# A change to a kernel

A Trainium2 kernel in Tile for eight cores. Each change is traced through the code before it is run; then its result is given, and at the end why.

## The inputs

From the reference program:

~~~python
kernel_name = 'mk_xattn_ffn_d1_seqx_r4_61f9c6'
~~~

The reference program's inputs, by name, type and shape, before any split over the cores:

~~~text
x: bfloat16 [4, 1024, 256]
ctx_1024: bfloat16 [4, 77, 256]
L0_xattn_Wq: bfloat16 [256, 256]
L0_xattn_bq: bfloat16 [256]
L0_xattn_Wk: bfloat16 [256, 256]
L0_xattn_bk: bfloat16 [256]
L0_xattn_Wv: bfloat16 [256, 256]
L0_xattn_bv: bfloat16 [256]
L0_xattn_Wo: bfloat16 [256, 256]
L0_xattn_bo: bfloat16 [256]
L0_ffn_w_fc: bfloat16 [1024, 256]
L0_ffn_b_fc: bfloat16 [1024]
L0_ffn_w_proj: bfloat16 [256, 1024]
L0_ffn_b_proj: bfloat16 [256]
~~~

## The kernel

This version passes the check below.

~~~python
import numpy as np
import ml_dtypes
from concourse import mybir
from concourse.kernels.custom_comms.mesh import tile_mesh_allgather_device
DT = mybir.dt
ALU = mybir.AluOpType
ACTF = mybir.ActivationFunctionType
AX = mybir.AxisListType
BF, F16, F32, I32 = DT.bfloat16, DT.float16, DT.float32, DT.int32
GROUPS = [list(range(8))]
NK = 77
GH = [6, 6, 4]
GOFF = [0, 512, 1024]
NT = 11
def tile_info():
    info = []
    for j in range(NT):
        g = min(j // 4, 2)
        c = j * 128 - GOFF[g]
        h0 = sum(GH[:g]) + c // NK
        info.append((g, c, min(h0, 13)))
    return info
INFO = tile_info()
def constants():
    p = np.arange(128)
    cb = np.zeros((128, 7, 160), np.float32)
    cb[p, 0, p] = 1.0
    cb[p, 1, 28 + p % 4] = -1.0
    cb[p, 1, 60 + p % 4] = -1.0
    cb[p, 2, 4 + p // 32] = -1.0
    cb[p, 2, 36 + p // 32] = -1.0
    cb[3, 3, :] = 1.0
    cb[4, 4, 64] = 1.0
    cb[5, 5, 64] = 1.0
    cb[2, 6, :] = 1.0
    ch = np.zeros((128, 176), np.float32)
    ch[p, p] = 1.0
    for j, (g, c, hb) in enumerate(INFO):
        f = c + p
        head = np.where(f < GH[g] * NK, sum(GH[:g]) + f // NK, -1)
        for i in range(3):
            ch[:, 128 + 3 * j + i] = head == hb + i
    for hl in range(6):
        ch[:96, 161 + hl] = p[:96] // 16 == hl
    kr = np.zeros((32, 1408), np.float32)
    for g in range(3):
        for hl in range(GH[g]):
            kr[sum(GH[:g]) + hl, GOFF[g] + hl * NK:GOFF[g] + (hl + 1) * NK] = 1.0
    return cb.astype(ml_dtypes.bfloat16), ch.astype(np.float16), kr.astype(np.float16)
def input_shard_spec():
    eight = ("core_a", "core_b", "hbm")
    return {
        "x": (("core_a", "core_b"), "hbm", None),
        "ctx_1024": (("core_a", "core_b"), None, None),
        "L0_ffn_w_fc": (eight, None),
        "L0_ffn_b_fc": (eight,),
        "L0_ffn_w_proj": (None, eight),
    }
class Event:
    def __init__(self):
        self.time = None
class Thread:
    def __init__(self, gen, prio, ready):
        self.gen, self.prio, self.ready, self.last = gen, prio, ready, None
        self.req, self.value, self.done = None, None, Event()
class Planner:
    HOP = 180
    SAME = 130
    def __init__(self, banks):
        self.free = {e: 0 for e in ("PE", "DVE", "ACT", "POOL", "SP")}
        self.banks = banks
        self.at = {(i, h): 0 for i in range(len(banks)) for h in range(2)}
        self.threads = []
    def spawn(self, gen, prio=0, ready=0):
        th = Thread(gen, prio, ready)
        self.threads.append(th)
        self.step(th)
        return th.done
    def step(self, th):
        while True:
            try:
                req = th.gen.send(th.value)
            except StopIteration:
                th.done.time = th.ready
                self.threads.remove(th)
                return
            th.value = None
            if req[0] == "free":
                for key in req[1][1]:
                    self.at[key] = th.ready
            elif req[0] == "set":
                req[1].time = th.ready
            elif req[0] == "at":
                th.ready = max(th.ready, req[1])
            elif req[0] == "spawn":
                th.value = [self.spawn(g, req[1], th.ready) for g in req[2]]
            else:
                th.req = req
                return
    def candidate(self, th):
        kind = th.req[0]
        if kind == "wait":
            if any(e.time is None for e in th.req[1:]):
                return None
            return max([th.ready] + [e.time for e in th.req[1:]])
        if kind == "bank":
            pick = self.pick(th.req[1])
            if pick is None:
                return None
            return max(th.ready, pick[0])
        lat = 0
        if th.last is not None and not (th.last == kind == "PE"):
            lat = self.SAME if th.last == kind else self.HOP
        return max(th.ready + lat, self.free[kind])
    def pick(self, n):
        best = None
        for i in range(len(self.banks)):
            a, b = self.at[(i, 0)], self.at[(i, 1)]
            if n == 2:
                opts = [(max(a, b), 0, [(i, 0), (i, 1)])] if a is not None and b is not None else []
            else:
                opts = []
                for h, t, o in ((0, a, b), (1, b, a)):
                    if t is not None:
                        opts.append((t, 0 if o is None else 1, [(i, h)]))
            for o in opts:
                if best is None or o[:2] < best[:2]:
                    best = o
        return best
    def run(self):
        while self.threads:
            best = None
            for th in self.threads:
                t = self.candidate(th)
                if t is not None:
                    key = (t + th.prio, th.prio)
                    if best is None or key < best[0]:
                        best = (key, t, th)
            assert best is not None, "planner stuck"
            _, t, th = best
            kind = th.req[0]
            if kind == "wait":
                th.ready, th.last = t, "X"
            elif kind == "bank":
                _, _, keys = self.pick(th.req[1])
                for k in keys:
                    self.at[k] = None
                i, h = keys[0]
                ap = self.banks[i][2] if len(keys) == 2 else self.banks[i][h]
                th.ready = t
                th.value = (ap, keys)
            else:
                th.ready = t + th.req[1]
                self.free[kind] = th.ready
                th.last = kind
            self.step(th)
def kernel(tc, ins, outs):
    nc = tc.nc
    cbn, chn, krn = constants()
    cbd = nc.inline_tensor(cbn, name="cbd")
    chd = nc.inline_tensor(chn, name="chd")
    krd = nc.inline_tensor(krn, name="krd")
    with (
        tc.sbuf_pool(name="const", bufs=1) as cp,
        tc.psum_pool(name="banks", bufs=1) as pp,
        tc.manual_schedule(),
    ):
        body(tc, ins, outs[0], cp, pp, cbd, chd, krd)
def body(tc, ins, out, cp, pp, cbd, chd, krd):
    nc = tc.nc
    V, S, P, T, Y = nc.vector, nc.scalar, nc.gpsimd, nc.tensor, nc.sync
    banks = []
    for i in range(4):
        pr = pp.tile([128, 1024], F32, name="pair%d" % i)
        banks.append((pr[:, 0:512], pr[:, 512:1024], pr[:]))
    pl = Planner(banks)
    def bc(ap2, k):
        return ap2.unsqueeze(2).to_broadcast([ap2.shape[0], ap2.shape[1], k])
    def vw(bank, dt, n):
        ap = bank[0]
        if dt != F32:
            ap = ap.bitcast(dt)
        return ap[:, 0:n]
    def tile(shape, dt, name):
        return cp.tile(shape, dt, name=name)
    cb = tile([128, 7, 160], BF, "cb")
    cid = tile([128, 160], BF, "cid")
    ch = tile([128, 176], F16, "ch")
    xt = tile([128, 4, 256], BF, "xt")
    ctxn = tile([NK, 256], BF, "ctxn")
    wraw = tile([128, 512], BF, "wraw")
    wnat = {nm: tile([128, 2, 256], BF, "nat" + nm) for nm in ("Wk", "Wq", "Wv", "Wo")}
    browA = tile([128, 288], BF, "browA")
    browB = tile([128, 256], BF, "browB")
    browC = tile([128, 256], BF, "browC")
    kb = tile([128, 1408], F16, "kb")
    def wload(eng, nm):
        eng.dma_start(out=wnat[nm][:], in_=ins["L0_xattn_" + nm][:, :].rearrange("(m p) k -> p m k", p=128))
    def bload(eng, br, i, key, n):
        eng.dma_start(out=br[i:i + 1, 0:n], in_=ins[key][:].unsqueeze(0))
    V.memset(browA[:], 0.0)
    V.memset(browB[:], 0.0)
    V.memset(browC[:], 0.0)
    Y.dma_start(out=xt[:], in_=ins["x"][:, :, :].rearrange("b (p t) d -> p (b t) d", t=4))
    S.dma_start(out=cid[:], in_=cbd[:, 0, :])
    bload(P, browA, 0, "L0_xattn_bq", 256)
    bload(P, browA, 1, "L0_xattn_bk", 256)
    wload(Y, "Wk")
    S.dma_start(out=ctxn[:], in_=ins["ctx_1024"][:, :, :].rearrange("b s d -> (b s) d"))
    wload(Y, "Wq")
    S.dma_start(out=ch[:], in_=chd[:, :])
    bload(P, browB, 2, "L0_xattn_bv", 256)
    bload(P, browB, 3, "L0_xattn_bo", 256)
    Y.dma_start(out=kb[96:128, :], in_=krd[:, :])
    Y.dma_start(out=wraw[:, 0:256], in_=ins["L0_ffn_w_fc"][:, :])
    Y.dma_start(out=wraw[:, 256:512].rearrange("p (m k) -> p m k", m=2),
                in_=ins["L0_ffn_w_proj"][:, :].rearrange("(m p) k -> p m k", p=128))
    Y.dma_start(out=cb[:, 1:7, :], in_=cbd[:, 1:7, :])
    wload(Y, "Wv")
    wload(Y, "Wo")
    bload(Y, browC, 5, "L0_ffn_b_fc", 128)
    bload(Y, browC, 4, "L0_ffn_b_proj", 256)
    idb = cid[:, 0:128]
    idh = ch[:, 0:128]
    vm = ch[:, 128:161].rearrange("p (j i) -> p j i", i=3)
    mk = ch[0:96, 161:167]
    wqT = tile([128, 2, 3, 128], BF, "wqT")
    V.memset(wqT[:], 0.0)
    bcol = tile([128, 6], F32, "bcol")
    V.memset(bcol[:], 0.0)
    nhalf = tile([128, 4], F32, "nhalf")
    V.memset(nhalf[:], -0.5)
    V.memset(kb[0:96, :], 0.0)
    nmx = [tile([128, 128], F16, "nmx%d" % t) for t in range(4)]
    for t in range(4):
        V.memset(nmx[t][:], 0.0)
    cx = [tile([128, 128], BF, "cx%d" % t) for t in range(4)]
    chid = [tile([128, 128], BF, "chid%d" % t) for t in range(4)]
    cw = tile([128, 64], BF, "cw")
    for c in cx:
        V.memset(c[:], 0.0)
        V.memset(c[:, 64:65], 1.0)
    vb0 = tile([128, 16, 17], F16, "vb0")
    V.memset(vb0[:], 0.0)
    for c in chid:
        P.memset(c[:], 0.0)
        P.memset(c[:, 64:65], 1.0)
    pl.free.update(DVE=2600, ACT=3700, POOL=4700, SP=7000)
    ev = {}
    def E(*key):
        return ev.setdefault(key, Event())
    def pow2c(amax, n, c, name, c0=0, width=64):
        e2 = tile([128, n], I32, name)
        yield ("DVE", 80)
        V.tensor_scalar(e2[:], amax.bitcast(I32), 0x7F800000, None, ALU.bitwise_and)
        yield ("DVE", 85)
        V.tensor_scalar(c[:, 0:64].rearrange("p (r b) -> p r b", r=2)[:, :, c0:c0 + n],
                        e2[:].bitcast(F32).unsqueeze(1).to_broadcast([128, 2, n]), 2.0 ** -126, 24.0, ALU.max, ALU.mult)
    mv = [tile([128, 2, 2], F32, "l1mv%d" % h) for h in range(2)]
    rs = [tile([128, 2], F32, "l1rs%d" % h) for h in range(2)]
    xnT = [tile([128, 2, 2, 128], F16, "xnT%d" % h) for h in range(2)]
    qt = tile([128, 3, 512], F16, "qt")
    def norm1(hf):
        yield ("at", 2750)
        st = tile([128, 2, 6], F32, "l1st%d" % hf)
        yield ("DVE", 820)
        for i in range(2):
            V.bn_stats(st[:, i, :], xt[:, 2 * hf + i, :])
        for i in range(2):
            V.bn_aggr(mv[hf][:, i, :], st[:, i, :])
        yield ("DVE", 70)
        V.tensor_scalar(rs[hf][:], mv[hf][:, :, 1], 1e-5, None, ALU.add)
        yield ("POOL", 664)
        P.tensor_tensor(rs[hf][:], rs[hf][:], nhalf[:, 0:2], ALU.pow)
        done = yield ("spawn", -400, [norm1x(hf, i) for i in range(2)])
        yield ("wait", *done)
        yield ("set", E("xn", hf))
    def norm1x(hf, i):
        xn = tile([128, 256], F16, "xn%d%d" % (hf, i))
        yield ("DVE", 256)
        V.tensor_scalar(xn[:], xt[:, 2 * hf + i, :], mv[hf][:, i, 0:1], rs[hf][:, i:i + 1], ALU.subtract, ALU.mult)
        b = yield ("bank", 1)
        ps = vw(b, F16, 256).rearrange("p (k r) -> p k r", k=2)
        yield ("PE", 210)
        for k in range(2):
            T.transpose(ps[:, k, :], xn[:, k * 128:(k + 1) * 128], idh)
        yield ("ACT", 264)
        S.copy(xnT[hf][:, :, i, :], ps[:])
        yield ("free", b)
    wT = {}
    def wtrans(nm, at):
        yield ("at", at)
        b = yield ("bank", 1)
        ps = vw(b, BF, 512).rearrange("p (k n) -> p k n", k=2)
        yield ("PE", 430)
        for m in range(2):
            for k in range(2):
                T.transpose(ps[:, k, m * 128:(m + 1) * 128], wnat[nm][:, m, k * 128:(k + 1) * 128], idb)
        if nm == "Wq":
            yield ("ACT", 530)
            S.copy(wqT[:, :, 0:2, 0:96], ps[:, :, 0:192].rearrange("p k (g c) -> p k g c", g=2))
            S.copy(wqT[:, :, 2, 0:64], ps[:, :, 192:256])
        else:
            w = tile([128, 2, 256], BF, "T" + nm)
            yield ("ACT", 478)
            S.copy(w[:], ps[:])
            wT[nm] = w
        yield ("free", b)
        yield ("set", E(nm))
    ctxT = tile([128, 2, 256], BF, "ctxT")
    def ctxtr():
        yield ("at", 3900)
        b = yield ("bank", 1)
        ps = vw(b, BF, 2 * (NK + 1)).rearrange("p (k n) -> p k n", k=2)
        yield ("PE", 150)
        for k in range(2):
            T.transpose(ps[:, k, 0:NK], ctxn[:, k * 128:(k + 1) * 128], idb[0:NK, 0:NK])
        yield ("DVE", 400)
        for k in range(2):
            V.tensor_copy(ctxT[:, k, 0:3 * NK].rearrange("p (r n) -> p r n", r=3), ps[:, k, 0:NK].unsqueeze(1).to_broadcast([128, 3, NK]))
        yield ("free", b)
        yield ("set", E("ctx"))
    def bcols():
        yield ("at", 4300)
        b = yield ("bank", 1)
        ps = vw(b, F32, 18).rearrange("p (g i) -> p g i", g=3)[0:96]
        yield ("PE", 30)
        for g in range(3):
            T.matmul(ps[:, g, :], browA[:, 96 * g:96 * g + 96], idb[:, 0:6], start=True, stop=True)
        yield ("DVE", 135)
        V.tensor_scalar(bcol[0:96, 0:3], ps[:, :, 0], 0.25, None, ALU.mult)
        V.tensor_copy(bcol[0:96, 3:6], ps[:, :, 1])
        yield ("free", b)
        yield ("set", E("bcol"))
    def keys(g):
        yield ("wait", E("Wk"), E("ctx"), E("bcol"))
        m = GH[g] * 16
        b = yield ("bank", 1)
        ps = vw(b, F32, NK)
        yield ("PE", 130)
        for k in range(2):
            T.matmul(ps[0:m, :], wT["Wk"][:, k, 96 * g:96 * g + m], ctxT[:, k, 0:NK], start=k == 0, stop=k == 1)
        yield ("DVE", 65 + GH[g] * 91)
        V.scalar_tensor_tensor(kb[0:m, GOFF[g]:GOFF[g] + GH[g] * NK].rearrange("p (h k) -> p h k", k=NK),
                               ps[0:m, :].unsqueeze(1).to_broadcast([m, GH[g], NK]), bcol[0:m, 3 + g:4 + g],
                               bc(mk[0:m, 0:GH[g]], NK), ALU.add, ALU.mult)
        yield ("free", b)
        yield ("set", E("k", g))
    def queries(hf):
        yield ("wait", E("xn", hf), E("Wq"), E("bcol"))
        done = yield ("spawn", -400, [query(hf, g) for g in range(3)])
        yield ("wait", *done)
        yield ("set", E("q", hf))
    def query(hf, g):
        b = yield ("bank", 1)
        ps = vw(b, F32, 256)
        yield ("PE", 300)
        for k in range(2):
            T.matmul(ps, wqT[:, k, g, :], xnT[hf][:, k, :, :], start=k == 0, stop=k == 1)
        yield ("ACT", 358)
        S.activation(qt[:, g, 256 * hf:256 * hf + 256], ps, ACTF.Identity, bias=bcol[:, g:g + 1], scale=0.25)
        yield ("free", b)
    def maxima(t):
        yield ("wait", E("q", t // 2), E("k", 0), E("k", 1), E("k", 2))
        b = yield ("bank", 2)
        ps = b[0].rearrange("p (g n) -> p g n", g=2)
        yield ("PE", 560)
        for g in range(2):
            T.matmul(ps[:, g, 0:462], qt[:, g, t * 128:(t + 1) * 128], kb[:, GOFF[g]:GOFF[g] + 462], start=True, stop=True)
        yield ("DVE", 1027)
        V.tensor_reduce(nmx[t][:, 96:108].rearrange("p (g h) -> p g h", g=2),
                        ps[:, :, 0:462].rearrange("p g (h k) -> p g h k", k=NK), AX.X, ALU.max, negate=True)
        yield ("free", b)
        yield ("wait", E("max2", t))
        b = yield ("bank", 1)
        ps = vw(b, F16, 128)
        yield ("PE", 107)
        T.transpose(ps, nmx[t][:], idh)
        yield ("DVE", 265)
        V.tensor_copy(qt[96:128, :, t * 128:(t + 1) * 128], ps[96:128, :].unsqueeze(1).to_broadcast([32, 3, 128]))
        yield ("free", b)
        yield ("set", E("m", t))
    def maxima2(t):
        yield ("wait", E("q", t // 2), E("k", 2))
        b = yield ("bank", 1)
        ps = vw(b, F32, 308)
        yield ("PE", 185)
        T.matmul(ps, qt[:, 2, t * 128:(t + 1) * 128], kb[:, GOFF[2]:GOFF[2] + 308], start=True, stop=True)
        yield ("DVE", 385)
        V.tensor_reduce(nmx[t][:, 108:112], ps.rearrange("p (h k) -> p h k", k=NK), AX.X, ALU.max, negate=True)
        yield ("free", b)
        yield ("set", E("max2", t))
    pt = tile([128, NT, 512], F16, "pt")
    def exps(hf):
        yield ("wait", E("m", 2 * hf), E("m", 2 * hf + 1))
        done = yield ("spawn", -200, [expq(hf, j0) for j0 in (0, 4, 8)])
        yield ("wait", *done)
        yield ("set", E("e", hf))
    def expq(hf, j0):
        n = min(4, NT - j0)
        b = yield ("bank", 2)
        ps = b[0].rearrange("p (j r) -> p j r", j=4)
        yield ("PE", 150 * n)
        for j in range(j0, j0 + n):
            T.matmul(ps[:, j - j0, :], kb[:, 128 * j:128 * j + 128], qt[:, INFO[j][0], 256 * hf:256 * hf + 256], start=True, stop=True)
        yield ("ACT", 50 + 214 * n)
        S.activation(pt[:, j0:j0 + n, 256 * hf:256 * hf + 256], ps[:, 0:n, :], ACTF.Exp)
        yield ("free", b)
    mine = tile([128, 640], BF, "mine")
    every = tile([128, 8, 640], BF, "every")
    def weights():
        yield ("at", 5300)
        wam = tile([128, 16], F32, "wam")
        yield ("DVE", 602)
        V.tensor_reduce(wam[:], wraw[:].rearrange("p (b k) -> p b k", k=32), AX.X, ALU.max, apply_absolute_value=True)
        yield from pow2c(wam[:], 16, cw, "ew")
        wc = cw[:, 0:16]
        wy = tile([128, 512], BF, "wy")
        wz = tile([128, 512], BF, "wz")
        yield ("POOL", 1000)
        P.tensor_tensor(wy[:].rearrange("p (b k) -> p b k", k=32), wraw[:].rearrange("p (b k) -> p b k", k=32), bc(wc, 32), ALU.add)
        yield ("POOL", 1330)
        P.tensor_tensor(wz[:, 0:256].rearrange("p (b k) -> p b k", k=32), wy[:, 0:256].rearrange("p (b k) -> p b k", k=32),
                        bc(wc[:, 0:8], 32), ALU.subtract)
        for m in range(2):
            P.tensor_tensor(wz[:, 256 + 128 * m:384 + 128 * m].rearrange("p (k b) -> p b k", b=4),
                            wy[:, 256 + 128 * m:384 + 128 * m].rearrange("p (b k) -> p b k", k=32),
                            bc(wc[:, 8 + 4 * m:12 + 4 * m], 32), ALU.subtract)
        b = yield ("bank", 1)
        ps = vw(b, BF, 512)
        yield ("PE", 430)
        for i in range(4):
            T.transpose(ps[:, i * 128:(i + 1) * 128], wz[:, i * 128:(i + 1) * 128], idb)
        yield ("ACT", 528)
        S.copy(mine[:, 0:256], ps[:, 0:256])
        S.copy(mine[:, 384:640], ps[:, 256:512])
        yield ("free", b)
        yield ("at", 7800)
        b = yield ("bank", 1)
        ps = vw(b, F32, 128)
        yield ("PE", 300)
        for k in range(2):
            T.matmul(ps, cb[:, 2, 4 - 4 * k:132 - 4 * k], mine[:, 128 * k:128 * k + 128], start=k == 0, stop=False)
        T.matmul(ps, cb[:, 5, 0:128], browC[:, 0:128], start=False, stop=True)
        yield ("ACT", 158)
        S.copy(mine[:, 256:384], ps)
        yield ("DVE", 202)
        V.tensor_tensor(mine[32:64, 256:384], ps[32:64, :], mine[32:64, 256:384], ALU.subtract)
        yield ("free", b)
        yield ("POOL", 6000)
        tile_mesh_allgather_device(tc, every[:], mine[:], "R P f -> S P R f", replica_groups=GROUPS)
        yield ("set", E("every"))
    vb = tile([128, NT, 3, 17], F16, "vb")
    def values():
        yield ("POOL", 151)
        P.tensor_copy(vb[:, :, :, 16], vm)
        yield ("wait", E("Wv"), E("ctx"))
        done = yield ("spawn", 300, [value(j0, n) for j0, n in ((0, 6), (6, 5))])
        yield ("wait", done[0])
        yield ("POOL", 166)
        P.tensor_copy(vb0[:, 0:3, :], vb[:, 0, :, :])
        yield ("wait", *done)
        yield ("set", E("vb"))
    def value(j0, n):
        b = yield ("bank", 1)
        ps = vw(b, F32, 288).rearrange("p (j i d) -> p j i d", j=6, i=3)
        yield ("PE", 120 * n)
        for j in range(j0, j0 + n):
            g, c, hb = INFO[j]
            for k in range(2):
                T.matmul(ps[:, j - j0, :, :], ctxT[:, k, c % NK:c % NK + 128], wT["Wv"][:, k, hb * 16:hb * 16 + 48], start=k == 0, stop=False)
            T.matmul(ps[:, j - j0, :, :], cb[:, 6, 0:128], browB[:, hb * 16:hb * 16 + 48], start=False, stop=True)
        yield ("DVE", 370)
        V.tensor_tensor(vb[:, j0:j0 + n, :, 0:16].rearrange("p j i d -> p (j i) d"), ps[:, 0:n].rearrange("p j i d -> p (j i) d"),
                        bc(vm[:, j0:j0 + n, :].rearrange("p j i -> p (j i)"), 16), ALU.mult)
        yield ("free", b)
    sp = tile([128, 256], BF, "sp")
    def corr():
        yield ("wait", E("every"))
        b = yield ("bank", 1)
        ps = vw(b, F32, 256)
        yield ("PE", 1300)
        for k in range(8):
            T.matmul(ps, cb[:, 1, 28 - 4 * k:156 - 4 * k], every[:, k, 384:640], start=k == 0, stop=False)
        T.matmul(ps, cb[:, 4, 0:128], browC[:], start=False, stop=True)
        yield ("ACT", 264)
        S.copy(sp[:], ps)
        yield ("DVE", 335)
        V.tensor_tensor(sp[32:64, :], ps[32:64, :], sp[32:64, :], ALU.subtract)
        yield ("free", b)
        yield ("set", E("sp"))
    x1 = [tile([128, 256], F32, "x1%d" % t) for t in range(4)]
    xqT = [tile([128, 3, 128], BF, "xqT%d" % t) for t in range(4)]
    def attend(t):
        def wt(shape, dt, nm):
            return tile(shape, dt, "%s%d" % (nm, t))
        yield ("wait", E("e", t // 2), E("vb"), E("Wo"))
        b = yield ("bank", 1)
        ps = vw(b, F32, 272).rearrange("p (h d) -> p h d", d=17)
        yield ("PE", 700)
        T.matmul(ps, pt[:, 0, t * 128:(t + 1) * 128], vb0[:], start=True, stop=True)
        for j in range(1, NT):
            hb = INFO[j][2]
            T.matmul(ps[:, hb:hb + 3, :], pt[:, j, t * 128:(t + 1) * 128], vb[:, j, :, :],
                     start=False, stop=True, skip_group_check=True)
        rd = wt([128, 16], F32, "rd")
        yield ("DVE", 165)
        V.reciprocal(rd[:], ps[:, :, 16])
        at = wt([128, 16, 16], F16, "at")
        yield ("DVE", 335)
        V.tensor_tensor(at[:], ps[:, :, 0:16], bc(rd[:], 16), ALU.mult)
        yield ("free", b)
        b = yield ("bank", 1)
        ps2 = vw(b, F16, 256).rearrange("p (k r) -> p k r", k=2)
        yield ("PE", 160)
        for k in range(2):
            T.transpose(ps2[:, k, :], at[:, 8 * k:8 * k + 8, :].rearrange("p h d -> p (h d)"), idh)
        atT = wt([128, 2, 128], F16, "atT")
        yield ("ACT", 264)
        S.copy(atT[:], ps2)
        yield ("free", b)
        b = yield ("bank", 1)
        ps3 = vw(b, F32, 256)
        yield ("PE", 600)
        T.matmul(ps3, idb, xt[:, t, :], start=True, stop=False)
        T.matmul(ps3, cb[:, 3, 0:128], browB[:], start=False, stop=False)
        for k in range(2):
            T.matmul(ps3, atT[:, k, :], wT["Wo"][:, k, :], start=False, stop=k == 1)
        st2 = wt([128, 6], F32, "st2")
        mv2 = wt([128, 2], F32, "mv2")
        rs2 = wt([128, 1], F32, "rs2")
        (kept,) = yield ("spawn", 0, [keep(t, ps3)])
        yield ("DVE", 331)
        V.bn_stats(st2[:], ps3)
        yield ("DVE", 75)
        V.bn_aggr(mv2[:], st2[:])
        yield ("DVE", 69)
        V.tensor_scalar(rs2[:], mv2[:, 1:2], 1e-5, None, ALU.add)
        yield ("POOL", 505)
        P.tensor_tensor(rs2[:], rs2[:], nhalf[:, 0:1], ALU.pow)
        xn2 = wt([128, 256], F32, "xn2")
        yield ("DVE", 452)
        V.tensor_scalar(xn2[:], ps3, mv2[:, 0:1], rs2[:], ALU.subtract, ALU.mult)
        yield ("wait", kept)
        yield ("free", b)
        xam = wt([128, 8], F32, "xam")
        yield ("DVE", 335)
        V.tensor_reduce(xam[:], xn2[:].rearrange("p (b k) -> p b k", k=32), AX.X, ALU.max, apply_absolute_value=True)
        yield from pow2c(xam[:], 8, cx[t], "ex%d" % t)
        xy = wt([128, 256], BF, "xy")
        yield ("DVE", 335)
        V.tensor_tensor(xy[:].rearrange("p (b k) -> p b k", k=32), xn2[:].rearrange("p (b k) -> p b k", k=32), bc(cx[t][:, 0:8], 32), ALU.add)
        b = yield ("bank", 1)
        ps4 = vw(b, BF, 384).rearrange("p (k r) -> p k r", k=3)
        yield ("PE", 240)
        T.transpose(ps4[:, 2, :], cx[t][:], idb)
        for k in range(2):
            T.transpose(ps4[:, k, :], xy[:, k * 128:(k + 1) * 128], idb)
        yield ("DVE", 265)
        V.tensor_copy(xqT[t][:], ps4)
        yield ("free", b)
        yield ("set", E("xq", t))
    def keep(t, ps3):
        yield ("ACT", 264)
        S.copy(x1[t][:], ps3)
    ov = out[:, :, :].rearrange("b (h p t) d -> p (b h) (t d)", h=2, t=4)
    def ffn(t):
        yield ("wait", E("xq", t), E("every"), E("e", 0), E("e", 1))
        h = tile([128, 8, 32, 4], F16, "h%d" % t)
        hq = tile([128, 9, 128], BF, "hq%d" % t)
        hy = tile([128, 8, 32, 4], BF, "hy%d" % t)
        ham = tile([128, 32], F32, "ham%d" % t)
        halves = yield ("spawn", 0, [hidden(t, n, h, hq, hy, ham) for n in range(2)])
        yield ("wait", halves[0])
        b = yield ("bank", 1)
        po = vw(b, F32, 256)
        yield ("PE", 600)
        for k in range(4):
            T.matmul(po, hq[:, k, :], every[:, k, 384:640], start=k == 0, stop=False)
        yield ("wait", halves[1], E("sp"))
        yield ("PE", 700)
        for k in range(4, 8):
            T.matmul(po, hq[:, k, :], every[:, k, 384:640], start=False, stop=False)
        T.matmul(po, hq[:, 8, :], sp[:], start=False, stop=True)
        outb = tile([128, 256], BF, "outb%d" % t)
        yield ("DVE", 335)
        V.tensor_tensor(outb[:], po, x1[t][:], ALU.add)
        yield ("free", b)
        recv = tile([128, 8, 256], BF, "recv%d" % t)
        yield ("POOL", 4300)
        tile_mesh_allgather_device(tc, recv[:], outb[:], "R P f -> S P R f", replica_groups=GROUPS)
        yield ("SP", 100)
        Y.dma_start(out=ov[:, 0:4, t * 256:(t + 1) * 256], in_=recv[:, 0:4, :])
        Y.dma_start(out=ov[:, 4:8, t * 256:(t + 1) * 256], in_=recv[:, 4:8, :])
    def hidden(t, n, h, hq, hy, ham):
        cs = slice(4 * n, 4 * n + 4)
        c = chid[t]
        b = yield ("bank", 1)
        ph = vw(b, F32, 512)
        yield ("PE", 900)
        for k in range(3):
            T.matmul(ph, xqT[t][:, k, :], every[:, cs, k * 128:(k + 1) * 128], start=k == 0, stop=k == 2)
        yield ("ACT", 478)
        S.activation(h[:, cs].rearrange("p c k b -> p c b k"), ph.rearrange("p (c b k) -> p c b k", b=4, k=32), ACTF.Gelu)
        yield ("free", b)
        yield ("DVE", 602)
        V.tensor_reduce(ham[:, 16 * n:16 * n + 16].rearrange("p (c b) -> p c b", b=4), h[:, cs].rearrange("p c k b -> p c b k"),
                        AX.X, ALU.max, apply_absolute_value=True)
        yield from pow2c(ham[:, 16 * n:16 * n + 16], 16, c, "eh%d%d" % (t, n), 16 * n)
        yield ("set", E("c", t, n))
        yield ("DVE", 335)
        V.tensor_tensor(hy[:, cs], h[:, cs], c[:, 16 * n:16 * n + 16].rearrange("p (c b) -> p c b", b=4).unsqueeze(2).to_broadcast([128, 4, 32, 4]), ALU.add)
        if n == 1:
            yield ("wait", E("c", t, 0))
        b = yield ("bank", 1)
        pq = vw(b, BF, 640)
        yield ("PE", 320 + 80 * n)
        if n == 1:
            T.transpose(pq[:, 512:640], c[:], idb)
        for k in range(4):
            T.transpose(pq[:, 128 * k:128 * k + 128], hy[:, 4 * n + k].rearrange("p k b -> p (k b)"), idb)
        yield ("ACT", 478 + 106 * n)
        S.copy(hq[:, 4 * n:4 * n + 4 + n, :], pq[:, 0:512 + 128 * n].rearrange("p (c k) -> p c k", k=128))
        yield ("free", b)
    for hf in range(2):
        pl.spawn(norm1(hf), -500)
    pl.spawn(ctxtr(), -300)
    pl.spawn(bcols(), -300)
    pl.spawn(wtrans("Wk", 3600), -300)
    pl.spawn(wtrans("Wq", 3950), -300)
    for g in range(3):
        pl.spawn(keys(g), -300)
    for hf in range(2):
        pl.spawn(queries(hf), -400)
        for t in (2 * hf, 2 * hf + 1):
            pl.spawn(maxima2(t), -300 + 50 * t)
            pl.spawn(maxima(t), -300 + 50 * t)
        pl.spawn(exps(hf), -200)
    pl.spawn(weights(), 0)
    pl.spawn(wtrans("Wv", 6400), 200)
    pl.spawn(wtrans("Wo", 6800), 300)
    pl.spawn(values(), 300)
    pl.spawn(corr(), 200)
    for t in range(4):
        pl.spawn(attend(t), 40 * t)
        pl.spawn(ffn(t), 40 * t + 20)
    pl.run()
~~~

## The check

Each version is built for the chip and then run in the instruction-level simulator with its race detector on. The run must end, and the outputs must be finite and agree with the reference within bounds. A version can fail by a data race, a semaphore race, a deadlock, NaN or inf, wrong values, a read of memory that it has not written, or a refusal by the build. The simulator fills memory that was never written with NaN and refuses most reads of bytes that still belong to an earlier tile. Tile gives a tile its slot at its first write; tiles of one tag take their slots in the order in which the code first writes them, while other ready work may be reordered; a deadlock over slots is found when the kernel is built.

## Change 1, to the kernel above

~~~diff
--- before.py
+++ after.py
@@ -70,7 +70,9 @@
         self.free = {e: 0 for e in ("PE", "DVE", "ACT", "POOL", "SP")}
         self.banks = banks
         self.at = {(i, h): 0 for i in range(len(banks)) for h in range(2)}
+        self.at[(len(banks) - 1, 1)] = None
         self.threads = []
+        self.idle = None
     def spawn(self, gen, prio=0, ready=0):
         th = Thread(gen, prio, ready)
         self.threads.append(th)
@@ -108,10 +110,14 @@
             if pick is None:
                 return None
             return max(th.ready, pick[0])
+        if kind == "any":
+            return min((self.start(th, e) + c, self.start(th, e)) for e, c in th.req[1].items())[1]
+        return self.start(th, kind)
+    def start(self, th, eng):
         lat = 0
-        if th.last is not None and not (th.last == kind == "PE"):
-            lat = self.SAME if th.last == kind else self.HOP
-        return max(th.ready + lat, self.free[kind])
+        if th.last is not None and not (th.last == eng == "PE"):
+            lat = self.SAME if th.last == eng else self.HOP
+        return max(th.ready + lat, self.free[eng])
     def pick(self, n):
         best = None
         for i in range(len(self.banks)):
@@ -150,7 +156,13 @@
                 th.ready = t
                 th.value = (ap, keys)
             else:
-                th.ready = t + th.req[1]
+                cost = th.req[1]
+                if kind == "any":
+                    _, kind, cost = min((self.start(th, e) + c, e, c) for e, c in th.req[1].items())
+                    th.value = kind
+                if kind == "PE" and self.idle is not None:
+                    self.idle(t - self.free[kind])
+                th.ready = t + cost
                 self.free[kind] = th.ready
                 th.last = kind
             self.step(th)
@@ -174,6 +186,14 @@
         pr = pp.tile([128, 1024], F32, name="pair%d" % i)
         banks.append((pr[:, 0:512], pr[:, 512:1024], pr[:]))
     pl = Planner(banks)
+    ENG = {"DVE": nc.vector, "ACT": nc.scalar, "POOL": nc.gpsimd}
+    def copy(e, out_, in_):
+        (S.copy if e == "ACT" else ENG[e].tensor_copy)(out_, in_)
+    warm = cp.tile([128, 512], BF, name="warm")
+    V.memset(warm[:], 0.0)
+    def idle(gap):
+        for _ in range(int((gap - 150) // 260)):
+            T.matmul(banks[3][1][:, 0:256], warm[:, 0:128], warm[:, 0:256], start=True, stop=True)
     def bc(ap2, k):
         return ap2.unsqueeze(2).to_broadcast([ap2.shape[0], ap2.shape[1], k])
     def vw(bank, dt, n):
@@ -186,7 +206,7 @@
     cb = tile([128, 7, 160], BF, "cb")
     cid = tile([128, 160], BF, "cid")
     ch = tile([128, 176], F16, "ch")
-    xt = tile([128, 4, 256], BF, "xt")
+    xt = [tile([128, 2, 256], BF, "xt%d" % h) for h in range(2)]
     ctxn = tile([NK, 256], BF, "ctxn")
     wraw = tile([128, 512], BF, "wraw")
     wnat = {nm: tile([128, 2, 256], BF, "nat" + nm) for nm in ("Wk", "Wq", "Wv", "Wo")}
@@ -201,10 +221,12 @@
     V.memset(browA[:], 0.0)
     V.memset(browB[:], 0.0)
     V.memset(browC[:], 0.0)
-    Y.dma_start(out=xt[:], in_=ins["x"][:, :, :].rearrange("b (p t) d -> p (b t) d", t=4))
-    S.dma_start(out=cid[:], in_=cbd[:, 0, :])
-    bload(P, browA, 0, "L0_xattn_bq", 256)
-    bload(P, browA, 1, "L0_xattn_bk", 256)
+    xv = ins["x"][:, :, :].rearrange("b (p t) d -> p (b t) d", t=4)
+    Y.dma_start(out=xt[0][:], in_=xv[:, 0:2, :])
+    S.dma_start(out=xt[1][:], in_=xv[:, 2:4, :])
+    Y.dma_start(out=cid[:], in_=cbd[:, 0, :])
+    bload(P, browA, 0, "L0_xattn_bk", 256)
+    bload(P, browA, 1, "L0_xattn_bq", 256)
     wload(Y, "Wk")
     S.dma_start(out=ctxn[:], in_=ins["ctx_1024"][:, :, :].rearrange("b s d -> (b s) d"))
     wload(Y, "Wq")
@@ -226,7 +248,10 @@
     mk = ch[0:96, 161:167]
     wqT = tile([128, 2, 3, 128], BF, "wqT")
     V.memset(wqT[:], 0.0)
-    bcol = tile([128, 6], F32, "bcol")
+    sel0 = tile([128, 80], BF, "sel0")
+    V.memset(sel0[:], 0.0)
+    V.memset(sel0[0:1, :], 1.0)
+    bcol = tile([128, 3], F32, "bcol")
     V.memset(bcol[:], 0.0)
     nhalf = tile([128, 4], F32, "nhalf")
     V.memset(nhalf[:], -0.5)
@@ -245,7 +270,10 @@
     for c in chid:
         P.memset(c[:], 0.0)
         P.memset(c[:, 64:65], 1.0)
-    pl.free.update(DVE=2600, ACT=3700, POOL=4700, SP=7000)
+    for _ in range(7):
+        T.matmul(banks[3][1], warm[:, 0:128], warm[:], start=True, stop=True)
+    pl.free.update(PE=3300, DVE=2600, ACT=3700, POOL=3700, SP=7000)
+    pl.idle = idle
     ev = {}
     def E(*key):
         return ev.setdefault(key, Event())
@@ -261,11 +289,11 @@
     xnT = [tile([128, 2, 2, 128], F16, "xnT%d" % h) for h in range(2)]
     qt = tile([128, 3, 512], F16, "qt")
     def norm1(hf):
-        yield ("at", 2750)
+        yield ("at", 2500 + 400 * hf)
         st = tile([128, 2, 6], F32, "l1st%d" % hf)
         yield ("DVE", 820)
         for i in range(2):
-            V.bn_stats(st[:, i, :], xt[:, 2 * hf + i, :])
+            V.bn_stats(st[:, i, :], xt[hf][:, i, :])
         for i in range(2):
             V.bn_aggr(mv[hf][:, i, :], st[:, i, :])
         yield ("DVE", 70)
@@ -278,14 +306,14 @@
     def norm1x(hf, i):
         xn = tile([128, 256], F16, "xn%d%d" % (hf, i))
         yield ("DVE", 256)
-        V.tensor_scalar(xn[:], xt[:, 2 * hf + i, :], mv[hf][:, i, 0:1], rs[hf][:, i:i + 1], ALU.subtract, ALU.mult)
+        V.tensor_scalar(xn[:], xt[hf][:, i, :], mv[hf][:, i, 0:1], rs[hf][:, i:i + 1], ALU.subtract, ALU.mult)
         b = yield ("bank", 1)
         ps = vw(b, F16, 256).rearrange("p (k r) -> p k r", k=2)
         yield ("PE", 210)
         for k in range(2):
             T.transpose(ps[:, k, :], xn[:, k * 128:(k + 1) * 128], idh)
-        yield ("ACT", 264)
-        S.copy(xnT[hf][:, :, i, :], ps[:])
+        e = yield ("any", {"ACT": 264, "DVE": 198})
+        copy(e, xnT[hf][:, :, i, :], ps[:])
         yield ("free", b)
     wT = {}
     def wtrans(nm, at):
@@ -327,23 +355,23 @@
         yield ("PE", 30)
         for g in range(3):
             T.matmul(ps[:, g, :], browA[:, 96 * g:96 * g + 96], idb[:, 0:6], start=True, stop=True)
-        yield ("DVE", 135)
-        V.tensor_scalar(bcol[0:96, 0:3], ps[:, :, 0], 0.25, None, ALU.mult)
-        V.tensor_copy(bcol[0:96, 3:6], ps[:, :, 1])
+        yield ("DVE", 70)
+        V.tensor_scalar(bcol[0:96, 0:3], ps[:, :, 1], 0.25, None, ALU.mult)
         yield ("free", b)
         yield ("set", E("bcol"))
     def keys(g):
-        yield ("wait", E("Wk"), E("ctx"), E("bcol"))
+        yield ("at", 4300)
+        yield ("wait", E("Wk"), E("ctx"))
         m = GH[g] * 16
         b = yield ("bank", 1)
         ps = vw(b, F32, NK)
         yield ("PE", 130)
         for k in range(2):
-            T.matmul(ps[0:m, :], wT["Wk"][:, k, 96 * g:96 * g + m], ctxT[:, k, 0:NK], start=k == 0, stop=k == 1)
-        yield ("DVE", 65 + GH[g] * 91)
-        V.scalar_tensor_tensor(kb[0:m, GOFF[g]:GOFF[g] + GH[g] * NK].rearrange("p (h k) -> p h k", k=NK),
-                               ps[0:m, :].unsqueeze(1).to_broadcast([m, GH[g], NK]), bcol[0:m, 3 + g:4 + g],
-                               bc(mk[0:m, 0:GH[g]], NK), ALU.add, ALU.mult)
+            T.matmul(ps[0:m, :], wT["Wk"][:, k, 96 * g:96 * g + m], ctxT[:, k, 0:NK], start=k == 0, stop=False)
+        T.matmul(ps[0:m, :], browA[:, 96 * g:96 * g + m], sel0[:, 0:NK], start=False, stop=True)
+        e = yield ("any", {"DVE": 65 + GH[g] * 91, "POOL": 40 + GH[g] * 165})
+        ENG[e].tensor_tensor(kb[0:m, GOFF[g]:GOFF[g] + GH[g] * NK].rearrange("p (h k) -> p h k", k=NK),
+                             ps[0:m, :].unsqueeze(1).to_broadcast([m, GH[g], NK]), bc(mk[0:m, 0:GH[g]], NK), ALU.mult)
         yield ("free", b)
         yield ("set", E("k", g))
     def queries(hf):
@@ -455,7 +483,7 @@
         yield ("POOL", 151)
         P.tensor_copy(vb[:, :, :, 16], vm)
         yield ("wait", E("Wv"), E("ctx"))
-        done = yield ("spawn", 300, [value(j0, n) for j0, n in ((0, 6), (6, 5))])
+        done = yield ("spawn", -100, [value(j0, n) for j0, n in ((0, 6), (6, 5))])
         yield ("wait", done[0])
         yield ("POOL", 166)
         P.tensor_copy(vb0[:, 0:3, :], vb[:, 0, :, :])
@@ -470,8 +498,8 @@
             for k in range(2):
                 T.matmul(ps[:, j - j0, :, :], ctxT[:, k, c % NK:c % NK + 128], wT["Wv"][:, k, hb * 16:hb * 16 + 48], start=k == 0, stop=False)
             T.matmul(ps[:, j - j0, :, :], cb[:, 6, 0:128], browB[:, hb * 16:hb * 16 + 48], start=False, stop=True)
-        yield ("DVE", 370)
-        V.tensor_tensor(vb[:, j0:j0 + n, :, 0:16].rearrange("p j i d -> p (j i) d"), ps[:, 0:n].rearrange("p j i d -> p (j i) d"),
+        e = yield ("any", {"DVE": 370, "POOL": 640})
+        ENG[e].tensor_tensor(vb[:, j0:j0 + n, :, 0:16].rearrange("p j i d -> p (j i) d"), ps[:, 0:n].rearrange("p j i d -> p (j i) d"),
                         bc(vm[:, j0:j0 + n, :].rearrange("p j i -> p (j i)"), 16), ALU.mult)
         yield ("free", b)
     sp = tile([128, 256], BF, "sp")
@@ -507,8 +535,8 @@
         yield ("DVE", 165)
         V.reciprocal(rd[:], ps[:, :, 16])
         at = wt([128, 16, 16], F16, "at")
-        yield ("DVE", 335)
-        V.tensor_tensor(at[:], ps[:, :, 0:16], bc(rd[:], 16), ALU.mult)
+        e = yield ("any", {"DVE": 335, "POOL": 567})
+        ENG[e].tensor_tensor(at[:], ps[:, :, 0:16], bc(rd[:], 16), ALU.mult)
         yield ("free", b)
         b = yield ("bank", 1)
         ps2 = vw(b, F16, 256).rearrange("p (k r) -> p k r", k=2)
@@ -516,13 +544,13 @@
         for k in range(2):
             T.transpose(ps2[:, k, :], at[:, 8 * k:8 * k + 8, :].rearrange("p h d -> p (h d)"), idh)
         atT = wt([128, 2, 128], F16, "atT")
-        yield ("ACT", 264)
-        S.copy(atT[:], ps2)
+        e = yield ("any", {"DVE": 198, "ACT": 264})
+        copy(e, atT[:], ps2)
         yield ("free", b)
         b = yield ("bank", 1)
         ps3 = vw(b, F32, 256)
         yield ("PE", 600)
-        T.matmul(ps3, idb, xt[:, t, :], start=True, stop=False)
+        T.matmul(ps3, idb, xt[t // 2][:, t % 2, :], start=True, stop=False)
         T.matmul(ps3, cb[:, 3, 0:128], browB[:], start=False, stop=False)
         for k in range(2):
             T.matmul(ps3, atT[:, k, :], wT["Wo"][:, k, :], start=False, stop=k == 1)
@@ -539,8 +567,11 @@
         yield ("POOL", 505)
         P.tensor_tensor(rs2[:], rs2[:], nhalf[:, 0:1], ALU.pow)
         xn2 = wt([128, 256], F32, "xn2")
-        yield ("DVE", 452)
-        V.tensor_scalar(xn2[:], ps3, mv2[:, 0:1], rs2[:], ALU.subtract, ALU.mult)
+        nm2 = wt([128, 1], F32, "nm2")
+        yield ("DVE", 70)
+        V.tensor_scalar(nm2[:], mv2[:, 0:1], rs2[:], -1.0, ALU.mult, ALU.mult)
+        yield ("ACT", 358)
+        S.activation(xn2[:], ps3, ACTF.Identity, bias=nm2[:], scale=rs2[:])
         yield ("wait", kept)
         yield ("free", b)
         xam = wt([128, 8], F32, "xam")
@@ -548,16 +579,16 @@
         V.tensor_reduce(xam[:], xn2[:].rearrange("p (b k) -> p b k", k=32), AX.X, ALU.max, apply_absolute_value=True)
         yield from pow2c(xam[:], 8, cx[t], "ex%d" % t)
         xy = wt([128, 256], BF, "xy")
-        yield ("DVE", 335)
-        V.tensor_tensor(xy[:].rearrange("p (b k) -> p b k", k=32), xn2[:].rearrange("p (b k) -> p b k", k=32), bc(cx[t][:, 0:8], 32), ALU.add)
+        e = yield ("any", {"DVE": 335, "POOL": 567})
+        ENG[e].tensor_tensor(xy[:].rearrange("p (b k) -> p b k", k=32), xn2[:].rearrange("p (b k) -> p b k", k=32), bc(cx[t][:, 0:8], 32), ALU.add)
         b = yield ("bank", 1)
         ps4 = vw(b, BF, 384).rearrange("p (k r) -> p k r", k=3)
         yield ("PE", 240)
         T.transpose(ps4[:, 2, :], cx[t][:], idb)
         for k in range(2):
             T.transpose(ps4[:, k, :], xy[:, k * 128:(k + 1) * 128], idb)
-        yield ("DVE", 265)
-        V.tensor_copy(xqT[t][:], ps4)
+        e = yield ("any", {"DVE": 265, "ACT": 370})
+        copy(e, xqT[t][:], ps4)
         yield ("free", b)
         yield ("set", E("xq", t))
     def keep(t, ps3):
@@ -583,8 +614,8 @@
             T.matmul(po, hq[:, k, :], every[:, k, 384:640], start=False, stop=False)
         T.matmul(po, hq[:, 8, :], sp[:], start=False, stop=True)
         outb = tile([128, 256], BF, "outb%d" % t)
-        yield ("DVE", 335)
-        V.tensor_tensor(outb[:], po, x1[t][:], ALU.add)
+        e = yield ("any", {"DVE": 335, "POOL": 567})
+        ENG[e].tensor_tensor(outb[:], po, x1[t][:], ALU.add)
         yield ("free", b)
         recv = tile([128, 8, 256], BF, "recv%d" % t)
         yield ("POOL", 4300)
@@ -619,11 +650,11 @@
             T.transpose(pq[:, 512:640], c[:], idb)
         for k in range(4):
             T.transpose(pq[:, 128 * k:128 * k + 128], hy[:, 4 * n + k].rearrange("p k b -> p (k b)"), idb)
-        yield ("ACT", 478 + 106 * n)
-        S.copy(hq[:, 4 * n:4 * n + 4 + n, :], pq[:, 0:512 + 128 * n].rearrange("p (c k) -> p c k", k=128))
+        e = yield ("any", {"ACT": 478 + 106 * n, "DVE": 335 + 65 * n})
+        copy(e, hq[:, 4 * n:4 * n + 4 + n, :], pq[:, 0:512 + 128 * n].rearrange("p (c k) -> p c k", k=128))
         yield ("free", b)
     for hf in range(2):
-        pl.spawn(norm1(hf), -500)
+        pl.spawn(norm1(hf), -900 + 400 * hf)
     pl.spawn(ctxtr(), -300)
     pl.spawn(bcols(), -300)
     pl.spawn(wtrans("Wk", 3600), -300)
@@ -637,9 +668,9 @@
             pl.spawn(maxima(t), -300 + 50 * t)
         pl.spawn(exps(hf), -200)
     pl.spawn(weights(), 0)
-    pl.spawn(wtrans("Wv", 6400), 200)
+    pl.spawn(wtrans("Wv", 6400), -100)
     pl.spawn(wtrans("Wo", 6800), 300)
-    pl.spawn(values(), 300)
+    pl.spawn(values(), -100)
     pl.spawn(corr(), 200)
     for t in range(4):
         pl.spawn(attend(t), 40 * t)
~~~

### Trace

1. Hunks in the diff's order.
 - Planner: `self.at[(len(banks) - 1, 1)] = None` reserves half 1 of pair 3. A new request kind "any" carries an engine-to-cost dict, and an idle hook is added.
 - Body: `ENG`, `copy`, `warm` [128,512] BF, and `idle`, which writes `banks[3][1]`.
 - `xt` becomes two tiles, with DMAs on Y and S. `browA` rows 0 and 1 swap bq and bk. New `sel0` [128,80]; `bcol` shrinks to 3 columns.
 - Seven warm matmuls; new `pl.free` values; norm1 "at" times and priorities change.
 - "any" on these copies: xnT, atT, xqT, hq (ACT or DVE).
 - "any" on these tensor_tensors: keys, value, at, xy, outb (DVE or POOL).
 - keys folds bk in by a matmul. xn2 moves to ACT with new `nm2`.
 - Priorities of Wv and values change.

2. Reserved half: can another stage receive `banks[3][1]`? `pick(1)` skips a half whose time is None, and `pick(2)` needs `a is not None and b is not None`. No "free" names key (3,1). Pairs 0 to 2 remain for two-bank requests, plus half (3,0). No stage shares the warm bank, and nothing reads it. `V.memset(warm[:], 0.0)` comes before its readers. The [128,512] fp32 output is 2 KiB, one bank.

3. Idle hook: it runs with `t - self.free["PE"]`, before `step(th)` emits the stage. A gap of 1000 gives int(850 // 260) = 3 matmuls into the reserved half; a gap of 0 gives range(-1), none. Each has start and stop, and open groups in other banks are untouched, since the Trainium skill puts the zero region at the output's own bank.

4. x split: `xv[:, 0:2, :]` fills xt[0] and `xv[:, 2:4, :]` fills xt[1]. norm1 reads `xt[hf][:, i, :]`, and attend reads `xt[t // 2][:, t % 2, :]`; t=0 gives (0,0), t=3 gives (1,1). The same four rows as before are addressed.

5. Biases: row 0 of browA is now bk and row 1 is bq. `bcol[0:96, 0:3]` takes `ps[:, :, 1]` times 0.25, which is bq. In keys, `browA[:, 96*g:96*g+m]` against `sel0[:, 0:NK]` sums only row 0 with weight 1, so it adds bk[c] to each of 77 columns. sel0 has 80 columns, and g=2 reads columns 192 to 256 of 288. The old formula (ps + bk)*mask is kept. bcol is no longer needed by keys, so the dropped wait on E("bcol") loses nothing.

6. xn2: `nm2 = mv2*rs2*(-1)`, then Identity(ps3*rs2 + nm2) = (ps3 - mean)*rs. rs2 and nm2 are [128,1] F32, written before use. ScalarE may read PSUM. The algebra agrees.

7. ACT/DVE copies: `copy` chooses `S.copy` or `nc.vector.tensor_copy`. Both engines may read PSUM, and the outputs are in SBUF. Legal for either choice.

8. DVE/POOL sites: keys runs `ENG[e].tensor_tensor(kb[...], ps[0:m, :]...)` with `ps = vw(b, F32, NK)`, a slice of a PSUM pair. value reads `ps[:, 0:n]`, at reads `ps[:, :, 0:16]`, outb reads `po`, all PSUM. Only xy reads SBUF alone (xn2 and cx). With e == "POOL" at any of the first four, GpSimd gets a PSUM operand. The Trainium skill's PSUM page says GpSimd has no PSUM ports and that such an operand fails the compiler's verifier. Question: does the planner ever choose POOL there?

9. Planner by hand, up to keys.
 - norm1(0): DVE 2600–3420, then 3550–3620, POOL 3800–4464.
 - norm1(1): DVE 3620–4440, then 4570–4640 (key 4070 beats ctxtr's 4140), POOL 4820–5484.
 - norm1x(0,0) DVE 4640–4896; norm1x(0,1) 4896–5152 (key 4496 against ctxtr's 4596).
 - ctxtr DVE 5152–5552 sets E("ctx") at 5552. Wk starts at 3600 with a 430 PE step and a 478 ACT step, so it is finished before that.
 - keys therefore become ready near 5552. After the wait, last is "X", so PE starts near 5732, with the three groups about 130 apart unless higher-priority PE work intervenes: ends near 5862, 5992, 6122.

10. DVE meanwhile: the two norm1x(1) steps take 5552–5808 and 5808–6064 at priority -400, then bcols about 6064–6134.
 - Group 0: DVE 6134+611 = 6745; POOL max(6042, 5484)+1030 = 7072. DVE is chosen.
 - Group 1: DVE 6745+611 = 7356; POOL 6172+1030 = 7202. POOL is chosen.
 The margin is 154, and xnT copies that land on DVE only push its time later. Could POOL be busy? The values stage's first POOL step (151) has ready 0 and goes near 3700. weights needs a DVE step of 602 and two more at priority 0 before its 1000-unit POOL step, and those lose to keys.

11. If PE order shifts the groups apart, does the fault vanish? Group 2 costs 429 on DVE and 700 on POOL, so a 272 backlog on DVE suffices. Two value stages (370 against 640), four attend stages (335 against 567, a backlog over 232) and four outb stages repeat the same choice. The choice compares only times and holds no memory test, so avoiding POOL at every site would need the times to favour DVE each time.

12. Ranking: the arithmetic, bank reservation and bias fold close. The first fault is a GpSimd tensor_tensor with a PSUM input, most likely in keys(1), fixed when the Python planner runs and independent of runtime order. The forecast is a refusal while the kernel is being built. The remaining doubt is the hand-run planner time at each site.

Verdict before the run: the build refuses it (chance of passing: 4 in 100).

### Result

The version was refused by the build.

~~~text
ValueError: I-296 (InstTensorTensor): ins[0], tensor 'pair0_102', is in PSUM, which the Pool engine (nc.gpsimd) cannot read or write, and the compiler refuses it. Issue this instruction on nc.vector or nc.scalar, or give it a tensor in SBUF
~~~

## Trying a fix

Step 8 found it: ins[0] on 'pair0_102' in I-296 is a PSUM half given to a Pool InstTensorTensor. The POOL entry has to go from all four PSUM sites: keys, value, at and outb; xy reads SBUF only and keeps it.

~~~diff
--- before.py
+++ after.py
@@ -370,5 +370,5 @@
             T.matmul(ps[0:m, :], wT["Wk"][:, k, 96 * g:96 * g + m], ctxT[:, k, 0:NK], start=k == 0, stop=False)
         T.matmul(ps[0:m, :], browA[:, 96 * g:96 * g + m], sel0[:, 0:NK], start=False, stop=True)
-        e = yield ("any", {"DVE": 65 + GH[g] * 91, "POOL": 40 + GH[g] * 165})
+        e = yield ("any", {"DVE": 65 + GH[g] * 91})
         ENG[e].tensor_tensor(kb[0:m, GOFF[g]:GOFF[g] + GH[g] * NK].rearrange("p (h k) -> p h k", k=NK),
                              ps[0:m, :].unsqueeze(1).to_broadcast([m, GH[g], NK]), bc(mk[0:m, 0:GH[g]], NK), ALU.mult)
@@ -499,5 +499,5 @@
                 T.matmul(ps[:, j - j0, :, :], ctxT[:, k, c % NK:c % NK + 128], wT["Wv"][:, k, hb * 16:hb * 16 + 48], start=k == 0, stop=False)
             T.matmul(ps[:, j - j0, :, :], cb[:, 6, 0:128], browB[:, hb * 16:hb * 16 + 48], start=False, stop=True)
-        e = yield ("any", {"DVE": 370, "POOL": 640})
+        e = yield ("any", {"DVE": 370})
         ENG[e].tensor_tensor(vb[:, j0:j0 + n, :, 0:16].rearrange("p j i d -> p (j i) d"), ps[:, 0:n].rearrange("p j i d -> p (j i) d"),
                         bc(vm[:, j0:j0 + n, :].rearrange("p j i -> p (j i)"), 16), ALU.mult)
@@ -536,5 +536,5 @@
         V.reciprocal(rd[:], ps[:, :, 16])
         at = wt([128, 16, 16], F16, "at")
-        e = yield ("any", {"DVE": 335, "POOL": 567})
+        e = yield ("any", {"DVE": 335})
         ENG[e].tensor_tensor(at[:], ps[:, :, 0:16], bc(rd[:], 16), ALU.mult)
         yield ("free", b)
@@ -615,5 +615,5 @@
         T.matmul(po, hq[:, 8, :], sp[:], start=False, stop=True)
         outb = tile([128, 256], BF, "outb%d" % t)
-        e = yield ("any", {"DVE": 335, "POOL": 567})
+        e = yield ("any", {"DVE": 335})
         ENG[e].tensor_tensor(outb[:], po, x1[t][:], ALU.add)
         yield ("free", b)
~~~

A dict with one key leaves the planner only DVE, which may read PSUM, and each of the four instructions has a single PSUM input. The other Pool operands are in SBUF. Planned times shift, so stages come out in another order, but seven bank halves still suffice for four open ffn groups and their hidden stages. A fault hidden by the refusal, in the warm matmuls or the new activation, remains possible but looks unlikely. Chance of passing: 88 in 100.

The patched version passed the check.

The run confirms that no refusal remains with POOL gone from keys, value, `at` and `outb`; the patched version was not run on a chip. The patch cures the fault for the check and gives up the planner's choice of GpSimd at those four stages, while xy keeps it. The run does not show which stage the message meant, and no hunk was tested alone. No other place needs mending.

## Why change 1 failed

The rule that decides the case is that GpSimd cannot touch PSUM; the message and the Trainium skill's PSUM page both give it. The planner's `min((self.start(th, e) + c, e, c) ...)` compares only finishing times and never where an operand lives. Before the change these stages asked for `"DVE"` by name and called `V`, so no timing could send them to GpSimd.

On a chip. The build refuses this version, so no program exists and nothing reaches a chip.

The trace in hindsight. The trace's forecast was right. Step 8 decided it, by the operands' memory.

Step 9 is false in "norm1x(0,0) DVE 4640–4896": a spawned thread has `last` None, so its key is 4464-400 = 4064, ahead of 4070, and it runs 4464–4720. The later times move: `ctxtr` runs on DVE 5046–5446, not "5152–5552"; norm1(1)'s second DVE step runs 4720–4790, not "4570–4640", and its POOL step 4970–5634, not "4820–5484". Step 10 inherits the error: bcols runs on DVE 5446–5516, not "about 6064–6134", and the two norm1x(1) steps run 5814–6070 and 6070–6326. Also in step 9, norm1x(0,1) runs 4790–5046, not "4896–5152", and E("ctx") is set at 5446, not "at 5552". The PE step of keys(0) therefore runs 5626–5756, not from "near 5732" to "near 5862". Higher-priority PE work does intervene: the first query's PE step has key 5814-400 = 5414, ahead of 5756-300 = 5456 for keys(1), and runs 5814–6114. The PE step of keys(1) thus cannot end "near 5992".

Step 10's "goes near 3700" is false: norm1(0)'s POOL key 2900 precedes 3600, so the values step runs 4464–4615.

The pick of keys(1), with its margin of 154, rests on these times, so it does not stand as computed. The refusal settles that POOL was chosen for some PSUM-reading stage, but not which one. The patched version removes POOL from all four, so its pass does not tell them apart.

To carry over. When a change lets a planner choose between VectorE and GpSimd for an instruction, check each operand's memory at every such site: if one is in PSUM, GpSimd must not be among the choices, however the times compare.
